# A change to a kernel

A Trainium2 kernel in raw Bass. Each change is traced through the code before it is run; then its result is given, and at the end why.

## The inputs

The reference program's inputs, by name, type and shape:

~~~text
x: float32 [3125, 128]
src: int32 [53125]
dst: int32 [53125]
edge_attr_4: float32 [53125, 4]
edge_type_64: int32 [53125]
L0_gnn_W_w: float32 [128, 128]
L0_gnn_W_b: float32 [128]
L0_gnn_a_w: float32 [4, 64]
L0_gnn_a_b: float32 [4]
L1_gnn_W: float32 [128, 128]
L2_gnn_agg_W: float32 [128, 128]
L2_gnn_agg_b: float32 [128]
L2_gnn_edge_W1: float32 [4, 128]
L2_gnn_edge_b1: float32 [128]
L2_gnn_edge_W2: float32 [128, 1]
L2_gnn_edge_b2: float32 [1]
L2_gnn_upd_W1: float32 [256, 128]
L2_gnn_upd_b1: float32 [128]
L2_gnn_upd_W2: float32 [128, 128]
L2_gnn_upd_b2: float32 [128]
L2_gnn_ln_g: float32 [128]
L2_gnn_ln_b: float32 [128]
L2_gnn_res_W: float32 [128, 128]
L3_gnn_W_self: float32 [128, 128]
L3_gnn_b_self: float32 [128]
L3_gnn_W_msg: float32 [128, 128]
L3_gnn_b_msg: float32 [128]
L3_gnn_rel_emb: float32 [64, 128]
~~~

## The kernel

This version passes the check below. Parts that the changes do not touch are left out, as marked.

~~~python
import concourse.bass as bass
from concourse import mybir
from contextlib import ExitStack
fp32 = mybir.dt.float32
bf16 = mybir.dt.bfloat16
fp32r = mybir.dt.float32r
i32 = mybir.dt.int32
ALU = mybir.AluOpType
ACT = mybir.ActivationFunctionType
AX = mybir.AxisListType.X
P = 128
F = 128
# ... lines 13 to 15 left out
ROW0 = F + H
KW = F + 2 * H
KB = 3
# ... lines 19 to 24 stand in the diff
NREL = 64
BIG = 1.0e30
PAD_DST = 1000000
# ... lines 28 to 31 left out
RBUF = 2
OBUF = 3
ABUF = 6
XBUF = 4
ACH = 5
CBUF = 6
RG = 3
RANK0 = 4096.0
def gnn_kernel(nc, ins, out):
    N = ins["x"].shape[0]
    E = ins["src"].shape[0]
    NB = -(-N // P)
    LASTR = N - (NB - 1) * P
    NN = NB * P
# ... lines 46 to 51 left out
    JN = NB + 1
    NT = NB * JN
    HT = JN // 2
    HW = HT * P
    NU = 2 * NB
    NBATCH = -(-NT // BT)
    BANKS = -(-NB // 4)
# ... lines 59 to 79 left out
    def blocks(i):
        return range(4 * i, min(4 * i + 4, NB))
    def nodes(i):
        return slice(blocks(i)[0], blocks(i)[-1] + 1)
# ... lines 84 to 87 left out
    def width(i):
        return len(blocks(i)) * P
# ... lines 90 to 98 left out
        q = [q for q in range(BANKS) if b in even(q)][0]
        return 4 * q + b - even(q)[0]
    def even_need(i):
# ... lines 102 to 107 stand in the diff
        return range(RG * g, min(RG * g + RG, NB))
    def kgroup(i):
        return range(KB * i, min(KB * i + KB, NB))
    tab = [nc.dram_tensor("tab0", (NN, ROW0), fp32, kind="Internal").ap()]
    tab += [nc.dram_tensor(f"tab{n}", (NN, F), fp32, kind="Internal").ap() for n in (1, 2, 3)]
    ndt = nc.dram_tensor("ndt", (NN, 2 * H), fp32, kind="Internal").ap()
    rows_d = nc.dram_tensor("rows_d", (2, NT * P), bf16, kind="Internal").ap()
    adj_d = nc.dram_tensor("adj_d", (BANKS, P, NB, 4 * P), bf16, kind="Internal").ap()
    crel_d = nc.dram_tensor("crel_d", (BANKS, NREL, 4 * P), fp32, kind="Internal").ap()
    rc_d = nc.dram_tensor("rc_d", (1, NN), fp32, kind="Internal").ap()
    ctx = ExitStack()
    with ctx:
        def sb(name, shape, dt=fp32):
            return ctx.enter_context(nc.sbuf_tensor(name, shape, dt))
        def sem(name):
            return ctx.enter_context(nc.semaphore(name))
# ... lines 124 to 135 left out
        ring = sb("ring", [P, 16640], bf16)
        big = sb("big", [P, 12928])
        X = sb("X", [P, NB, F])
        XT = sb("XT", [P, NN])
        T0 = sb("T0", [P, NB, ROW0])
        bias3 = T0[:, :, 0:F]
        T1_0, RC_0, AG_0, NX_0, BIG_W = 0, 3200, 6400, 9728, 12928
        T1f = big[:, T1_0:T1_0 + NN]
        T1 = T1f.rearrange("p (b f) -> p b f", f=F)
# ... lines 145 to 148 left out
        NX = big[:, NX_0:NX_0 + NN].rearrange("p (b f) -> p b f", f=F)
# ... lines 150 to 174 left out
        OH = ring[:, 0:2 * RG * OHW].rearrange("p (r i c j) -> p r i c j", r=2, i=RG, c=CW)
        CG = CW // 4
        PAIRS = ring[:, 3120:3120 + RG * OHW // 2].rearrange("p (g s j) -> p g s j", s=2, j=JN)
        QUADS = ring[:, 4000:4000 + 2 * RG * CG * JN].rearrange("p (r i g j) -> p r i g j", r=2, i=RG, g=CG)
        Wp = ring[:, 6240:6240 + 2 * PAYS * NBC].rearrange("p (b w c k t) -> p b w c k t", w=2, c=CW, k=3, t=2)
        sb2 = ring[:, 14240:14240 + 2 * RG * CW].rearrange("p (m t) -> p m t", t=2)
        LO = ring[:, 0:2 * P * CW].rearrange("p (r n c) -> p r n c", r=2, c=CW)
        Wk = ring[:, 12240:12240 + 2 * NBC].rearrange("p (b k c) -> p b k c", k=2, c=CW)
        sbm = ring[:, 13240:13240 + NBC].rearrange("p (b c) -> p b c", c=CW)
# ... lines 184 to 189 stand in the diff
        adjf = adjf_r[:, :].rearrange("p (r n) -> p r n", r=XBUF)
        identr = identr_r[:, :]
        crel = ring[:, 9472:9472 + 4 * 4 * P].bitcast(fp32).rearrange("p (r n) -> p r n", r=2)
        crelT = ring[:, 11520:11520 + 4 * CT].bitcast(fp32).rearrange("p (r n) -> p r n", r=2)
        adj3 = ring[:, 0:3 * ACH * 4 * P].rearrange("p (r k n) -> p r k n", r=3, k=ACH)
        crel3 = ring[:, 7680:7680 + 4 * 4 * P].bitcast(fp32).rearrange("p (r n) -> p r n", r=2)
        vo = sb("vo", [P, 3 * BT * (VW + P)])
        vals = vo[:, 0:3 * BT * VW].rearrange("p (r t k) -> p r t k", r=3, t=BT)
        ohd = vo[:, 3 * BT * VW:3 * BT * (VW + P)].rearrange("p (r t k) -> p r t k", r=3, t=BT)
# ... lines 199 to 219 left out
        SLr = sb("SLr", [P, 2, NT], bf16)
        SLd = vo[:, 1700:1700 + JN * BP].bitcast(bf16).rearrange("p (j b t) -> p j b t", j=JN, t=2)
        EWS = sb("EWS", [P, NT])
# ... lines 223 to 233 left out
        iota = sb("iota", [P, P])
# ... lines 235 to 297 left out
        bself = sb("bself", [P, F])
        bmsg = sb("bmsg", [P, F])
# ... lines 300 to 327 left out
        cnt = sb("cnt", [P, NB])
        rc = sb("rc", [P, NB])
        PS = ctx.enter_context(nc.psum_tensor("PS", [P, 4096], fp32))
        def bank(i):
            return PS[:, 512 * i:512 * (i + 1)]
# ... lines 333 to 396 left out
        row_in = [[sem(f"row_in{k}_{r}") for r in range(RBUF)] for k in range(2)]
        hots_src = sem("hots_src")
        hots_dst = sem("hots_dst")
        gathered_up = sem("gathered_up")
        scattered = sem("scattered")
# ... lines 402 to 404 left out
        vals_ready = sem("vals_ready")
        sums_cp = sem("sums_cp")
        hots_wide = sem("hots_wide")
        cnt_ready = sem("cnt_ready")
# ... lines 409 to 423 left out
        ohs_ready = sem("ohs_ready")
        adj_mm = sem("adj_mm")
        rel_mm = sem("rel_mm")
# ... lines 427 to 439 stand in the diff
        mm2_add = sem("mm2_add")
        silu2 = sem("silu2")
        xr = sem("xr")
# ... lines 443 to 445 left out
        up1 = sem("up1")
        up1_sum = sem("up1_sum")
        up1_act = sem("up1_act")
# ... lines 449 to 456 stand in the diff
        g_tab = sem("g_tab")
        passed = sem("passed")
        g_max = sem("g_max")
# ... lines 460 to 477 left out
        def norm_wait(eng, n, piece=2):
            eng.wait_ge(norm_act, 3 * n - 2 + piece)
            if piece:
                eng.wait_ge(norm_dve, 2 * n - 2 + piece)
        def general_of(eng):
            eng.wait_ge(gen_ready, 1)
            return eng.value_load(gen_i[0:1, 0:1], min_val=0, max_val=1)
# ... lines 485 to 487 left out
            return 2 + NCH * (gen_own(L) + 2 * NB) + (L >= 2)
        def gen_past(L):
# ... lines 490 to 495 stand in the diff
            acts = sum(1 for n in range(s + 1) if on_act(n))
            if acts:
                eng.wait_ge(wide_act, acts)
            if s + 1 - acts:
                eng.wait_ge(wide_dve, s + 1 - acts)
        def chunk_of(s):
            return s // NB * NCK + s % NB // ACH
        def chunk(n):
# ... lines 504 to 510 stand in the diff
        @block.sync
        def _(sp):
# ... lines 513 to 530 left out
            sp.dma_start(X[:, 0:HNB, :], ins["x"][0:HNB * P, :].rearrange("(b p) f -> p b f", p=P)).then_inc(x_in, 16)
            sp.dma_start(X[:, HNB:NB - 1, :], ins["x"][HNB * P:(NB - 1) * P, :].rearrange("(b p) f -> p b f", p=P)).then_inc(x_in, 16)
            sp.dma_start(X[0:LASTR, NB - 1, :], ins["x"][(NB - 1) * P:N, :]).then_inc(x_in, 16)
# ... lines 534 to 546 left out
            def row_load(k, h, sem_, to=rows):
                sp.dma_start(to[:, k, h % RBUF, :], rows_d[k:k + 1, h * HW:(h + 1) * HW].to_broadcast([P, HW])).then_inc(sem_[h % RBUF], 16)
# ... lines 549 to 565 left out
            for h in range(RBUF, NU):
                if h >= 2 * RBUF:
                    sp.wait_ge(hots_src, 2 * (h - RBUF + 1))
                row_load(0, h, row_in[0])
                row_load(1, h, row_in[1])
            general = general_of(sp)
            with sp.If(general == 1):
                sp.dma_start(tab[0].rearrange("(b p) f -> p b f", p=P), T0[:, :, :]).then_inc(g_tab, 16)
                sp.wait_ge(g_nodes, 1)
                sp.dma_start(ndt.rearrange("(b p) f -> p b f", p=P), nodeE).then_inc(g_tab, 16)
# ... lines 576 to 578 left out
            sp.dma_start(rcB, rc_d.to_broadcast([P, NN])).then_inc(rc_out, 16)
            for q in range(BANKS):
                w = even_width(q)
# ... lines 582 to 606 stand in the diff
                    n = q * NCK + i
                    c0, c1 = i * ACH, min(i * ACH + ACH, NB)
                    if n == 3:
                        norm_wait(sp, 3)
# ... lines 611 to 620 stand in the diff
            for piece, (b0_, b1_) in enumerate(PIECES):
                norm_wait(sp, 5, piece)
                b1_ = min(b1_, NB - 1)
                sp.dma_start(out[b0_ * P:b1_ * P, :].rearrange("(b p) f -> p b f", p=P), X[:, b0_:b1_, :]).then_inc(out_done, 16)
            sp.dma_start(out[(NB - 1) * P:N, :], X[0:LASTR, NB - 1, :]).then_inc(out_done, 16)
            sp.wait_ge(out_done, 16 * 4)
        @block.gpsimd
        def _(pool):
            G = nc.gpsimd
            G.iota(iota_i[:, :], pattern=[[1, P]], base=0, channel_multiplier=0).then_inc(iotas, 1)
            G.iota(m16_i[:, :], pattern=[[0, P // 16], [1, 16]], base=0, channel_multiplier=0).then_inc(iotas, 1)
            G.iota(pcol_i[:, :], pattern=[[0, 1]], base=0, channel_multiplier=1).then_inc(iotas, 1)
            G.iota(thr_i[:, :], pattern=[[P, NB]], base=0, channel_multiplier=0).then_inc(iotas, 1)
            pool.wait_ge(consts, 1)
            G.memset(attr[MAIN:P, :], 0.0).then_inc(pool_consts, 1)
            pool.wait_ge(pool_consts, 1)
            G.memset(zeros[:, :], 0.0).then_inc(pool_consts, 1)
            G.memset(onesb[:, :], 1.0).then_inc(pool_consts, 1)
            G.memset(SLc[:, :, :, :], 0.0).then_inc(pool_consts, 1)
            G.memset(attrS[:, :, ATT:ATW], 1.0).then_inc(pool_consts, 1)
            pool.wait_ge(iotas, 4)
            G.tensor_copy(IJ[:, :], iota_i[:, 1:JN + 1]).then_inc(pool_consts, 1)
            G.tensor_copy(IB, iota_i[:, 1:NB + 1].unsqueeze(2).to_broadcast([P, NB, CW])).then_inc(pool_consts, 1)
            pool.wait_ge(base_ready, 1)
            pool.wait_ge(fields_ready, 1)
            for b in range(NB):
                at = pool.value_load(cbi[0:1, b:b + 1], min_val=0, max_val=NCH - CW)
                G.tensor_copy(Wk[:, b, :, :], comb[:, 0:2, bass.ds(at, CW)])
                G.tensor_copy(Wp[:, b, 0, :, :, :], comb[:, 2:5, bass.ds(at, CW)].rearrange("p k c -> p c k").unsqueeze(3).to_broadcast([P, CW, 3, 2])).then_inc(win_cp, 1)
            pool.wait_ge(attr_tr, 4)
            G.tensor_copy(IN, iota_i[:, :].unsqueeze(2).to_broadcast([P, P, CW])).then_inc(pool_consts, 1)
            for h in range(2):
                cs = slice(16 * HALF[h][0], 16 * (HALF[h][-1] + 1))
                pool.wait_ge(ew_act, 3 * h + 2)
                G.tensor_tensor(ewr[:, cs], EW[:, cs], ewp[:, 0, cs], ALU.subtract).then_inc(ew_sub, 1)
                pool.wait_ge(ew_act, 3 * h + 3)
                pool.wait_ge(ew_sub, 2 * h + 1)
                G.tensor_tensor(ewp[:, 2, cs], ewr[:, cs], ewp[:, 1, cs], ALU.subtract).then_inc(ew_sub, 1)
                pool.wait_ge(ew_sub, 2 * h + 2)
                for b in (range(0, EARLY), range(EARLY, NB))[h]:
                    at = pool.value_load(cbi[0:1, b:b + 1], min_val=0, max_val=NCH - CW)
                    G.tensor_copy(Wp[:, b, 1, :, :, :], ewp[:, :, bass.ds(at, CW)].rearrange("p k c -> p c k").unsqueeze(3).to_broadcast([P, CW, 3, 2])).then_inc(win_ew, 1)
            pool.wait_ge(place_done, NB)
            G.memset(vals[:, :, :, ROW0:VW], 1.0).then_inc(ones_col, 1)
            general = general_of(pool)
            def sums_gather(L):
                wide = ROW0 if L == 0 else F
                kind, ago = min(L, 1), max(L - 1, 0) * NCH
                with pool.Fori(0, NCH) as c:
                    pool.wait_ge(g_idxs[kind], c + (ago + 1))
                    pool.sem_inc(passed, 1)
                    G.indirect_dma_start(g_row[:, 0:wide], None, tab[L],
                                         bass.IndirectOffsetOnAxis(ap=g_idx[:, 0:1], axis=0)).then_inc(g_got[kind], 16)
                    if L == 0:
                        G.indirect_dma_start(g_nd, None, ndt,
                                             bass.IndirectOffsetOnAxis(ap=g_dix[:, 0:1], axis=0)).then_inc(g_got[kind], 16)
                    if L == 3:
                        G.indirect_dma_start(g_rel, None, ins["rel_emb"],
                                             bass.IndirectOffsetOnAxis(ap=g_dix[:, 0:1], axis=0)).then_inc(g_got[kind], 16)
            with pool.If(general == 1):
                pool.wait_ge(g_tab, 16)
                with pool.Fori(0, NCH) as c:
                    pool.wait_ge(g_max_i, c + 1)
                    pool.sem_inc(passed, 1)
                    G.indirect_dma_start(g_row, None, tab[0],
                                         bass.IndirectOffsetOnAxis(ap=g_idx[:, 0:1], axis=0)).then_inc(g_max_got, 16)
                pool.wait_ge(g_tab, 32)
# ... lines 688 to 690 left out
                pool.wait_ge(g_self, 1)
                G.tensor_tensor(NX.rearrange("p b (h f) -> p b h f", h=H), T0[:, :, 0:F].rearrange("p b (h f) -> p b h f", h=H),
                                wself[:, :, :].unsqueeze(3).to_broadcast([P, NB, H, FH]), ALU.mult).then_inc(g_self, 1)
# ... lines 694 to 717 stand in the diff
        def turn_steps(n):
            return [m for m in (2 * (n - REST), 2 * (n - REST) + 1) if 0 <= m < BANKS]
        def key_steps(n):
# ... lines 721 to 735 left out
        def xt_wait(eng, n, i):
            if i < HBANK:
                eng.wait_ge(xt_dve, (n - 1) * HBANK + i + 1)
            else:
                eng.wait_ge(xt_act, (n - 1) * (BANKS - HBANK) + i - HBANK + 1)
        @block.scalar
        def _(act):
# ... lines 743 to 840 left out
            def slots_twice(some):
# ... lines 842 to 844 left out
                C.copy(SLr2[:, ts, :], SLr[:, 1, ts].unsqueeze(2).to_broadcast([P, n, 2])).then_inc(pairs_ready, 1)
            def hots_widened(k, turn):
                n = len(batch(k))
                act.wait_ge(hots_dst, turn * NBATCH + k + 1)
                if k >= 3:
                    act.wait_ge(scattered, turn * NT + batch_end(k - 3))
# ... lines 851 to 888 left out
            def sums_copy(b):
                act.wait_ge(scattered, (b + 1) * JN)
                C.copy(SUMS[:, b, :], bank(6 + b % 2)[:, 0:VW]).then_inc(sums_cp, 1)
            for k in range(NBATCH):
                n = len(batch(k))
                act.wait_ge(z_ready, k + 1)
                if k >= 3:
                    act.wait_ge(scattered, batch_end(k - 3))
                C.activation(vals[:, k % 3, 0:n, F:ROW0], lz[:, k % 2, 0:n, :], ACT.Exp, bias=negc[:, 0:1]).then_inc(w_ready, 1)
# ... lines 898 to 906 left out
            general = general_of(act)
# ... lines 908 to 913 left out
            def deviations(n, h):
                s = slice(*((0, HNB), (HNB, NB))[h])
                act.wait_ge(var_ready, 2 * n - 1 + h)
                C.activation(rstd[:, s], mb[:, s], ACT.Sqrt, bias=eps[:, 0:1], scale=1.0 / F).then_inc(std_ready, 1)
# ... lines 918 to 931 left out
            def split(n, src, ready):
                for i in range(BANKS + 1):
                    if i < BANKS:
                        ready(i)
                        C.copy(XP[:, nodes(i), 0, :], src[:, nodes(i), :]).then_inc(xp_top, 1)
                    if i:
                        act.wait_ge(xp_rest, BANKS * n + i)
                        C.copy(XP[:, nodes(i - 1), 1, :], AG[:, cols(i - 1)].rearrange("p (b f) -> p b f", f=F)).then_inc(xp_mid, 1)
            C.copy(SLd, SLc[:, 1, :, :].unsqueeze(3).to_broadcast([P, JN, BP, 2])).then_inc(pairs_ready, 1)
            def round_rows(n, i):
                norm_wait(act, n, piece_of(i))
                C.copy(XH[:, nodes(i), :], X[:, nodes(i), :]).then_inc(xp_top, 1)
# ... lines 944 to 946 left out
            scaled_rows(X, range(0, QNB))
            for i in range(QBANK):
                round_rows(1, i)
            scaled_rows(X, range(QNB, HNB - 4))
# ... lines 951 to 953 left out
            scaled_rows(X, ACT2)
            act.wait_ge(rc_tr, 1)
            C.copy(crow[:, :], bank(7)[0:NB, 0:P]).then_inc(rc_cp, 1)
            def rel_rows(q):
# ... lines 958 to 964 stand in the diff
                for b in range(NB):
                    s = q * NB + b
                    act.wait_ge(adj_mm, s + 1)
                    if s >= XBUF:
# ... lines 969 to 975 stand in the diff
                    if q and b == 4:
                        rel_rows(q - 1)
                act.wait_ge(rel_mm, (q + 1) * NB)
                C.copy(crelT[:, q % 2, 0:w // 2], bank(5 + q % 2)[:, 0:w // 2]).then_inc(crelT_cp, 1)
            rel_rows(BANKS - 1)
            normalise(2, X)
            copy_xt(1)
            for i in range(BANKS):
# ... lines 984 to 999 stand in the diff
            normalise(3, T1)
            normalise(4, X)
# ... lines 1002 to 1004 left out
            for s in range(BANKS * NB):
                if on_act(s):
                    to, raw = to_widen(act, s)
                    C.copy(to, raw).then_inc(wide_act, 1)
            normalise(5, X)
        @block.vector
        def _(dve):
            done = [0]
            V = nc.vector
            def link(instr):
                done[0] += 1
                instr.then_inc(dve_order, 1)
                dve.wait_ge(dve_order, done[0])
            def loose(instr):
                done[0] += 1
                instr.then_inc(dve_order, 1)
                return done[0]
# ... lines 1022 to 1026 left out
            V.memset(X[:, NB - 1, :], 0.0).then_inc(padded, 1)
# ... lines 1028 to 1036 left out
            V.tensor_scalar(edge_f[0:NG, 2, :], edge_f[0:NG, 2, :], 0.0, float(NREL - 1), ALU.max, ALU.min).then_inc(edge_cast, 1)
# ... lines 1038 to 1066 left out
            V.tensor_scalar(comb[:, 4, :], TY[:, :], -float(NREL), None, ALU.add).then_inc(fields_ready, 1)
# ... lines 1068 to 1150 left out
            link(V.tensor_scalar(ov[:, :, :], rank[:, :, :], float(P), None, ALU.is_ge))
            loose(V.scalar_tensor_tensor(lo[:, :, :], ov[:, :, :], -float(P), rank[:, :, :], ALU.mult, ALU.add))
            link(V.tensor_tensor(dg[:, :, :], sbm, IB, ALU.is_equal))
            link(V.scalar_tensor_tensor(jr[:, :, :], dg[:, :, :], float(JN), sbm, ALU.mult, ALU.subtract))
            link(V.tensor_tensor(jr[:, :, :], jr[:, :, :], ov[:, :, :], ALU.mult))
            link(V.tensor_tensor(jr2[:, :, :, :].rearrange("p b c t -> p (b c) t"),
                                 jr[:, :, :].rearrange("p b c -> p (b c)").unsqueeze(2).to_broadcast([P, NBC, 2]),
                                 sbm.rearrange("p b c -> p (b c)").unsqueeze(2).to_broadcast([P, NBC, 2]), ALU.add))
            def slot_weights(b):
                dve.wait_ge(slots_cp, b + 1)
                v = bank(5 + b % 2)[:, 3 * JN:6 * JN].rearrange("p (k j) -> p j k", k=3)
                V.tensor_reduce(EWS[:, b * JN:(b + 1) * JN], v, AX, ALU.add).then_inc(ews_done, 1)
# ... lines 1163 to 1169 stand in the diff
                n = len(batch(k))
                if k >= 3:
                    dve.wait_ge(hots_wide, turn * NBATCH + k - 2)
                t = batch(k)
                dve.wait_ge(pairs_ready, 4 if turn else 1 + (t[-1] >= (NB - 1) * JN))
                V.tensor_tensor(ohb[:, k % 3, 0:n, :].rearrange("p t (h d) -> p t h d", d=2),
                                iotab[:, :].rearrange("p (h d) -> p h d", d=2).unsqueeze(1).to_broadcast([P, n, P // 2, 2]),
                                SLr2[:, t[0]:t[-1] + 1, :].unsqueeze(2).to_broadcast([P, n, P // 2, 2]), ALU.is_equal).then_inc(hots_dst, 1)
            def first_need(h):
                return max(0, (HT * h) // BT - 4)
# ... lines 1180 to 1236 left out
            def gathered(k, c0, c1):
                n = len(batch(k))
                a = -(-n // 3)
                v = PS[:, (k % 3) * 1024:(k % 3) * 1024 + 512 * a].rearrange("p (a m) -> p a m", a=a)
                return v[:, :, 0:GW * min(n, 3)].rearrange("p a (i m) -> p a i m", m=GW)[:, :, :, c0:c1]
# ... lines 1242 to 1261 left out
            def own_group(i, step):
                if step == 0:
                    dve.wait_ge(sums_cp, blocks(i)[-1] + 1)
# ... lines 1265 to 1267 left out
            for k in range(NBATCH):
                n = len(batch(k))
                a = -(-n // 3)
                dve.wait_ge(gathered_up, batch_end(k))
                zk = z[:, k % 2, 0:n, :].rearrange("p (a i) h -> p a i h", a=a)
                V.tensor_reduce(zk, gathered(k, F, F + 4 * H).rearrange("p a i (t h) -> p a i h t", t=4), AX, ALU.add).then_inc(z_step, 1)
# ... lines 1274 to 1283 left out
                V.tensor_tensor(va[:, :, :, 0:F].rearrange("p a i (h f) -> p a i h f", h=H),
                                gathered(k, 0, F).rearrange("p a i (h f) -> p a i h f", h=H),
                                va[:, :, :, F:ROW0].unsqueeze(4).to_broadcast([P, a, n // a, H, FH]), ALU.mult).then_inc(vals_ready, 1)
# ... lines 1287 to 1292 left out
            def sums(L):
                kind, K, past = min(L, 1), gen_own(L), gen_past(L)
# ... lines 1295 to 1306 left out
                dve.wait_ge(g_step[kind], past + 2)
                with dve.Fori(0, NCH) as c:
                    m = dve.snap(c * (K + 2 * NB))
                    if L == 0:
                        V.tensor_scalar(g_dcl, SD[:, 1, bass.ds(c, 1)], float(N - 1), None, ALU.min).then_inc(g_step[kind], 1)
# ... lines 1312 to 1343 left out
            general = general_of(dve)
# ... lines 1345 to 1383 left out
            V.reciprocal(rc[:, :], rc[:, :]).then_inc(cnt_ready, 1)
# ... lines 1385 to 1404 left out
            def normalise(dst, *steps):
# ... lines 1406 to 1420 left out
                def scale(h):
# ... lines 1422 to 1442 left out
            def split(n, src):
                def low(i):
                    dve.wait_ge(xp_mid, BANKS * (n - 1) + i + 1)
                    V.tensor_tensor(XP[:, nodes(i), 2, :], AG[:, cols(i)].rearrange("p (b f) -> p b f", f=F), XP[:, nodes(i), 1, :], ALU.subtract).then_inc(xp_low, 1)
                for i in range(BANKS):
                    dve.wait_ge(xp_top, BANKS * n + i + 1)
                    V.tensor_tensor(AG[:, cols(i)].rearrange("p (b f) -> p b f", f=F), src[:, nodes(i), :], XP[:, nodes(i), 0, :], ALU.subtract).then_inc(xp_rest, 1)
# ... lines 1450 to 1452 left out
            def set_hots(q, j, buf):
# ... lines 1454 to 1460 left out
                V.tensor_tensor(buf[:, 2 * OH1:2 * OH1 + CT].rearrange("p (n b) -> p n b", b=4), IN1[:, P - NREL:P, :],
                                d[:, 2, :].unsqueeze(1).to_broadcast([P, NREL, 4]), ALU.is_equal).then_inc(ohs_ready, 1)
# ... lines 1463 to 1468 left out
            for q in range(BANKS):
                if q >= 2:
                    dve.wait_ge(rel_mm, (q - 1) * NB)
                if q:
                    set_hots(q, NB, ohx[:, q % 2, :])
                for b in range(NB):
                    s = q * NB + b
                    if s >= 3:
                        dve.wait_ge(rel_mm, s - 2)
                    set_hots(q, b, ohs[:, s % 3, :])
                    if q == 0:
                        for i in range(BANKS):
                            if b == min(1 + i, NB - 1):
                                dve.wait_ge(xp_top, i + 1)
                                V.tensor_tensor(XL[:, nodes(i), :], X[:, nodes(i), :], XH[:, nodes(i), :].bitcast(fp32), ALU.subtract).then_inc(xp_rest, 1)
# ... lines 1484 to 1493 left out
            for i in range(BANKS):
                dve.wait_ge(mm2, i + 1)
                V.tensor_tensor(NX[:, nodes(i), :], psum4(i), bagg[:, :].unsqueeze(1).to_broadcast([P, len(blocks(i)), F]), ALU.add).then_inc(mm2_add, 1)
            split(1, T1)
            for i in range(BANKS):
                dve.wait_ge(silu2, i + 1)
                dve.wait_ge(xr, i + 1)
                V.tensor_tensor(NX[:, nodes(i), :], psum4(i), bu2[:, :].unsqueeze(1).to_broadcast([P, len(blocks(i)), F]), ALU.add).then_inc(xr_add, 1)
            loose(V.tensor_tensor(X[:, :, :], X[:, :, :], lnb[:, :].unsqueeze(1).to_broadcast([P, NB, F]), ALU.add))
            def sums_out2(q):
                dve.wait_ge(scattered, NT + JN * (blocks(q)[-1] + 1))
# ... lines 1505 to 1507 left out
            def sums_at(k):
                return [q for q in range(BANKS) if k == (JN * (blocks(q)[-1] + 1) - 1) // BT + 3]
# ... lines 1510 to 1512 left out
            for k in range(NBATCH):
                n = len(batch(k))
                a = -(-n // 3)
                if k:
                    for h in units_at(k):
# ... lines 1518 to 1527 stand in the diff
                if (JN * (blocks(q)[-1] + 1) - 1) // BT + 3 >= NBATCH:
                    sums_out2(q)
            with dve.If(general == 1):
# ... lines 1531 to 1538 left out
            def add_update(i):
                dve.wait_ge(up2, i + 1)
                return loose(V.tensor_tensor(NX[:, nodes(i), :], psum4(i), NX[:, nodes(i), :], ALU.add))
            for i in range(2):
                hidden_sum(i)
            normalise(T1, hidden_ahead, add_update, stats)
            def add_xb(i):
                dve.wait_ge(g_done, i + 1)
                return loose(V.tensor_tensor(NX[:, nodes(i), :], T1[:, nodes(i), :], X[:, nodes(i), :], ALU.add))
            normalise(X, add_xb, stats)
            for i in range(BANKS):
# ... lines 1550 to 1556 stand in the diff
                V.tensor_tensor(NX[:, nodes(i), :], psum4(i), bias3[:, nodes(i), :], ALU.add).then_inc(xr_add, 1)
            def sums_out3(q):
                dve.wait_ge(acc, BANKS + q + 1)
                V.tensor_tensor(AG[:, even_cols(q)], bank(6 + q % 2)[:, 0:even_width(q)], rcB[:, even_cols(q)], ALU.mult).then_inc(ag_ready, 1)
            for s in range(BANKS * NB):
                if not on_act(s):
                    to, raw = to_widen(dve, s)
# ... lines 1564 to 1570 stand in the diff
            settle()
            with dve.If(general == 1):
                sums(3)
            def add_message(i):
                dve.wait_ge(post, BANKS + i + 1)
                return loose(V.tensor_tensor(NX[:, nodes(i), :], psum4(i), NX[:, nodes(i), :], ALU.add))
            normalise(X, add_message, stats)
        @block.tensor
        def _(pe):
# ... lines 1580 to 1627 left out
            def rank_sums(b):
# ... lines 1629 to 1632 left out
                to = bank(5 + b % 3)
# ... lines 1634 to 1687 left out
            def slot_rows(q):
                n = len(blocks(q)) * JN
                pe.wait_ge(slots_cp, blocks(q)[-1] + 1)
# ... lines 1691 to 1695 left out
            def keys(i):
# ... lines 1697 to 1701 left out
                for k, b in enumerate(kgroup(i)):
                    to = bank(i % 4)[:, k * KW:(k + 1) * KW]
# ... lines 1704 to 1753 left out
            def spot(k, i):
                return (k % 3) * 1024 + 512 * (i // 3) + GW * (i % 3)
            def gather0(k):
                if k >= 3:
                    pe.wait_ge(vals_ready, k - 2)
                for i, t in enumerate(batch(k)):
                    h, l = t // HT, t % HT
                    pe.wait_ge(hots_src, 2 * h + 2)
                    to = spot(k, i)
# ... lines 1763 to 1793 left out
            def sums(L):
                kind, K, past = min(L, 1), gen_own(L), gen_past(L)
# ... lines 1796 to 1802 left out
                with pe.Fori(0, NCH) as c, pe.Fori(0, NB) as w:
                    m = pe.snap(c * (K + 2 * NB) + w * 2)
                    pe.wait_ge(g_step[kind], m + (past + K + 3))
# ... lines 1806 to 1809 left out
                pe.wait_ge(g_step[kind], past + gen_total(L))
            general = general_of(pe)
# ... lines 1812 to 1820 left out
            pe.wait_ge(cnt_ready, 1)
            T.transpose(bank(7)[0:NB, 0:P], rc[:, :], ident[:, :]).then_inc(rc_tr, 1)
            def build(s):
                q, b = s // NB, s % NB
                if b == 0:
                    pe.wait_ge(ohs_ready, q * JN + 2)
# ... lines 1827 to 1830 left out
                pe.wait_ge(ohs_ready, q * JN + b + 2)
# ... lines 1832 to 1850 left out
                o.then_inc(rel_mm, 1)
# ... lines 1852 to 1859 left out
            def apply1(s):
# ... lines 1861 to 1867 left out
                to = bank(3 + q % 2)
# ... lines 1869 to 1916 left out
                pe.wait_ge(xr_add, i + 1)
                T.matmul(PS[:, cols(i)], Wu1[:, 0, :], XT[:, cols(i)], start=True, stop=True).then_inc(upx, 1)
            pe.wait_ge(upx_cp, BANKS)
# ... lines 1920 to 1931 stand in the diff
                    o.then_inc(gathered_up, 1)
# ... lines 1933 to 1938 stand in the diff
                    if j == 0 and b % 4 == 0 and q >= 2:
                        pe.wait_ge(ag_ready, 1 * BANKS + q - 1)
                    T.matmul(bank(6 + q % 2)[:, (b % 4) * P:(b % 4 + 1) * P], vals[:, k % 3, i, 0:F], ohd[:, k % 3, i, :],
                             start=j == 0, stop=j == JN - 1).then_inc(scattered, 1)
            gather2(0)
            gather2(1)
            for k in range(NBATCH):
                if k + 2 < NBATCH:
                    gather2(k + 2)
                scatter2(k)
            with pe.If(general == 1):
# ... lines 1950 to 1966 left out
            for q in range(BANKS):
                w = even_width(q)
                to = bank(6 + q % 2)
                if q >= 2:
                    pe.wait_ge(ag_ready, 2 * BANKS + q - 1)
                for b in range(NB):
                    s = q * NB + b
                    widened(pe, s)
# ... lines 1975 to 1981 stand in the diff
            dense(post, lambda i: pe.wait_ge(ag_ready, 2 * BANKS + (even_need(i) if i < 6 else BANKS)), [(AG, WmT[:, :])])
_INS = {'x': 'x', 'src': 'src', 'dst': 'dst', 'attr': 'edge_attr_4', 'typ': 'edge_type_64',
        'W_w': 'L0_gnn_W_w', 'W_b': 'L0_gnn_W_b', 'a_w': 'L0_gnn_a_w', 'a_b': 'L0_gnn_a_b', 'W1': 'L1_gnn_W',
# ... lines 1985 to 2004 left out
~~~

## The check

Each version is built for the chip and then run in the instruction-level simulator with its race detector on. The run must end, and the outputs must be finite and agree with the reference within bounds. A version can fail by a data race, a semaphore race, a deadlock, NaN or inf, wrong values, a read of memory that it has not written, or a refusal by the build. The simulator fills memory that was never written with NaN and refuses most reads of bytes that still belong to an earlier tile.

## Change 1, to the kernel above

~~~diff
--- before.py
+++ after.py
@@ -19,6 +19,8 @@
 VW = ROW0 + 1
 GW = 160
 BT = 6
+FAR = 2
+GBUF = 4
 ATT = 96
 ATK = ATT + 3
 ATW = ATK + 1
@@ -102,6 +104,16 @@
         return 1 + [q for q in range(BANKS) if blocks(i)[-1] in even(q)][0]
     def batch(k):
         return range(BT * k, min(BT * k + BT, NT))
+    def near(k):
+        return batch(k)[:BT - FAR] if len(batch(k)) == BT else batch(k)
+    def far(k):
+        return batch(k)[len(near(k)):]
+    def near_until(t):
+        return sum(1 for k in range(NBATCH) for n in near(k) if n < t)
+    def far_batches(k):
+        return sum(1 for n in range(k + 1) if len(far(n)))
+    def far_uses(k):
+        return sum(1 for n in range(k % 3, k + 1, 3) if len(far(n)))
     def source(t):
         return t % JN if t % JN < NB else t // JN
     def trio(g):
@@ -184,6 +196,8 @@
         IB = ring[:, 13740:13740 + NBC].rearrange("p (b c) -> p b c", c=CW)
         OH1 = 128 * 4
         CT = NREL * 4
+        far_row = ring[:, 3328:3328 + 2 * NT].bitcast(i32)
+        far_sum = ring[:, 4640:4640 + 2 * NT].bitcast(fp32)
         ohs = ring[:, 0:3 * (2 * OH1 + CT)].rearrange("p (r n) -> p r n", r=3)
         ohx = ring[:, 3840:3840 + 2 * (2 * OH1 + CT)].rearrange("p (r n) -> p r n", r=2)
         adj = ring[:, 6400:6400 + ABUF * 4 * P].rearrange("p (r n) -> p r n", r=ABUF)
@@ -427,13 +441,13 @@
         adj_cp = sem("adj_cp")
         adjf_cp = sem("adjf_cp")
         identr_ready = sem("identr_ready")
-        adj_out = [sem(f"adj_out{n}") for n in range(ABUF)]
+        adj_io = [sem(f"adj_io{n}") for n in range(ABUF)]
         applied = sem("applied")
         acc = sem("acc")
         crel_cp = sem("crel_cp")
         crel_tr = sem("crel_tr")
         crelT_cp = sem("crelT_cp")
-        crel_out = [sem(f"crel_out{n}") for n in range(2)]
+        crel_io = [sem(f"crel_io{n}") for n in range(2)]
         ag_ready = sem("ag_ready")
         post = sem("post")
         mm2 = sem("mm2")
@@ -449,8 +463,10 @@
         up2 = sem("up2")
         g_done = sem("g_done")
         bias3_step = sem("bias3_step")
-        adj_in = [sem(f"adj_in{n}") for n in range(CBUF)]
-        crel_in = [sem(f"crel_in{n}") for n in range(2)]
+        rows2_out = sem("rows2_out")
+        far_step = sem("far_step")
+        far_in = [sem(f"far_in{n}") for n in range(3)]
+        far_ready = sem("far_ready")
         wide_act = sem("wide_act")
         wide_dve = sem("wide_dve")
         out_done = sem("out_done")
@@ -490,6 +506,10 @@
             return sum(gen_total(n) for n in range(1, L))
         def batch_end(k):
             return min(BT * (k + 1), NT)
+        def adj_stored(r):
+            return 16 * len(range(r, BANKS * NB, ABUF))
+        def crel_stored(r):
+            return 16 * len(range(r, BANKS, 2))
         def on_act(s):
             return s % 2 == 0
         def widened(eng, s):
@@ -504,7 +524,7 @@
             return adj3[:, n % CBUF, :, :] if n % CBUF < 3 else adj3v[:, n % CBUF - 3, :, :]
         def to_widen(eng, s):
             n = chunk_of(s)
-            eng.wait_ge(adj_in[n % CBUF], 16 * (n // CBUF + 1))
+            eng.wait_ge(adj_io[n % CBUF], adj_stored(n % CBUF) + 16 * (n // CBUF + 1))
             eng.wait_ge(applied, NB * BANKS + max(0, s - XBUF + 1))
             w = even_width(s // NB)
             return adjf[:, s % XBUF, 0:w], chunk(n)[:, s % NB % ACH, 0:w]
@@ -582,25 +602,26 @@
                 for b in range(NB):
                     s = q * NB + b
                     sp.wait_ge(adj_cp, s + 1)
-                    sp.dma_start(adj_d[q][:, b, 0:w], adj[:, s % ABUF, 0:w]).then_inc(adj_out[s % ABUF], 16)
+                    sp.dma_start(adj_d[q][:, b, 0:w], adj[:, s % ABUF, 0:w]).then_inc(adj_io[s % ABUF], 16)
                 sp.wait_ge(crel_cp, q + 1)
-                sp.dma_start(crel_d[q][:, 0:w], crel[0:NREL, q % 2, 0:w]).then_inc(crel_out[q % 2], 16)
+                sp.dma_start(crel_d[q][:, 0:w], crel[0:NREL, q % 2, 0:w]).then_inc(crel_io[q % 2], 16)
             with sp.If(general == 1):
                 norm_wait(sp, 1)
                 sp.dma_start(tab[1].rearrange("(b p) f -> p b f", p=P), X[:, :, :]).then_inc(g_tab, 16)
             for r in range(ABUF):
-                sp.wait_ge(adj_out[r], 16 * len(range(r, BANKS * NB, ABUF)))
+                sp.wait_ge(adj_io[r], adj_stored(r))
             for r in range(2):
-                sp.wait_ge(crel_out[r], 16 * len(range(r, BANKS, 2)))
+                sp.wait_ge(crel_io[r], crel_stored(r))
             sp.wait_ge(applied, BANKS * NB)
-            with sp.If(general == 1):
-                sp.wait_ge(silu2, BANKS)
-                sp.dma_start(tab[2].rearrange("(b p) f -> p b f", p=P), T1).then_inc(g_tab, 16)
             for h in range(NU):
                 if h >= RBUF:
                     sp.wait_ge(hots_src, 2 * NU + h - RBUF + 1)
                 row_load(0, h, row_in[0])
-            sp.wait_ge(gathered_up, 2 * NT)
+                if h == RBUF - 1:
+                    for i in range(BANKS):
+                        sp.wait_ge(silu2, i + 1)
+                        sp.dma_start(tab[2].rearrange("(b p) f -> p b f", p=P)[:, nodes(i), :], T1[:, nodes(i), :]).then_inc(rows2_out, 16)
+            sp.wait_ge(gathered_up, NT + near_until(NT))
             for q in range(BANKS):
                 w = even_width(q)
                 for i in range(NCK):
@@ -611,10 +632,10 @@
                     if n >= CBUF:
                         m = n - CBUF
                         widened(sp, m // NCK * NB + min(m % NCK * ACH + ACH, NB) - 1)
-                    sp.dma_start(chunk(n)[:, 0:c1 - c0, 0:w], adj_d[q][:, c0:c1, 0:w]).then_inc(adj_in[n % CBUF], 16)
+                    sp.dma_start(chunk(n)[:, 0:c1 - c0, 0:w], adj_d[q][:, c0:c1, 0:w]).then_inc(adj_io[n % CBUF], 16)
                 if q >= 2:
                     sp.wait_ge(acc, BANKS + q - 1)
-                sp.dma_start(crel3[0:NREL, q % 2, 0:w], crel_d[q][:, 0:w]).then_inc(crel_in[q % 2], 16)
+                sp.dma_start(crel3[0:NREL, q % 2, 0:w], crel_d[q][:, 0:w]).then_inc(crel_io[q % 2], 16)
             with sp.If(general == 1):
                 norm_wait(sp, 4)
                 sp.dma_start(tab[3].rearrange("(b p) f -> p b f", p=P), X[:, :, :]).then_inc(g_tab, 16)
@@ -694,24 +715,32 @@
             with pool.If(general == 1):
                 pool.wait_ge(g_tab, 48)
                 sums_gather(1)
-            pool.wait_ge(cnt_ready, 1)
-            for i in range(BANKS):
-                s = nodes(i)
-                n = len(blocks(i))
-                pool.wait_ge(gathered_up, NT + NT * (i + 1) // (BANKS + 2))
-                G.tensor_tensor(bias3[:, s, :], cnt[:, s].unsqueeze(2).to_broadcast([P, n, F]),
-                                bmsg[:, :].unsqueeze(1).to_broadcast([P, n, F]), ALU.mult).then_inc(bias3_step, 1)
-                pool.wait_ge(bias3_step, 2 * i + 1)
-                G.tensor_tensor(bias3[:, s, :], bias3[:, s, :], bself[:, :].unsqueeze(1).to_broadcast([P, n, F]), ALU.add).then_inc(bias3_step, 1)
+            pool.wait_ge(rel_mm, BANKS * NB)
+            pool.wait_ge(ohs_ready, BANKS * JN)
+            G.iota(far_row, pattern=[[0, NB], [P, JN]], base=P, channel_multiplier=0).then_inc(far_step, 1)
+            pool.wait_ge(far_step, 1)
+            G.iota(far_row.rearrange("p (b j) -> p b j", j=JN)[:, :, NB], pattern=[[P, NB]], base=P, channel_multiplier=0).then_inc(far_step, 1)
+            pool.wait_ge(far_step, 2)
+            G.tensor_tensor(far_sum, far_row, SLr[:, 0, :], ALU.add).then_inc(far_step, 1)
+            pool.wait_ge(far_step, 3)
+            G.tensor_scalar(far_row, far_sum, float(NN - 1), None, ALU.min).then_inc(far_step, 1)
+            pool.wait_ge(far_step, 4)
+            pool.wait_ge(rows2_out, 16 * BANKS)
+            for k in range(NBATCH):
+                if len(far(k)):
+                    if k >= 3:
+                        pool.wait_ge(scattered, NT + batch_end(k - 3))
+                    for t in far(k):
+                        G.indirect_dma_start(vals[:, k % 3, t - BT * k, 0:F], None, tab[2],
+                                             bass.IndirectOffsetOnAxis(ap=far_row[:, t:t + 1], axis=0)).then_inc(far_in[k % 3], 16)
             with pool.If(general == 1):
-                pool.wait_ge(g_tab, 64)
                 sums_gather(2)
             for i in range(BANKS):
                 norm_wait(pool, 3, piece_of(i))
                 G.tensor_tensor(T1[:, nodes(i), :], T1[:, nodes(i), :],
                                 lng[:, :].unsqueeze(1).to_broadcast([P, len(blocks(i)), F]), ALU.mult).then_inc(g_done, 1)
             with pool.If(general == 1):
-                pool.wait_ge(g_tab, 80)
+                pool.wait_ge(g_tab, 64)
                 sums_gather(3)
         KEY0 = REST - (-BANKS // 2)
         NSTEP = max(NB + 3, KEY0 + KGROUPS + 2)
@@ -958,7 +987,7 @@
                 w = even_width(q)
                 act.wait_ge(crel_tr, q + 1)
                 if q >= 2:
-                    act.wait_ge(crel_out[q % 2], 16 * (q // 2))
+                    act.wait_ge(crel_io[q % 2], 16 * (q // 2))
                 C.copy(crel[0:NREL, q % 2, 0:w], bank(7)[0:NREL, 0:w]).then_inc(crel_cp, 1)
             for q in range(BANKS):
                 w = even_width(q)
@@ -969,7 +998,7 @@
                         act.wait_ge(applied, s - XBUF + 1)
                     C.copy(adjf[:, s % XBUF, 0:w], bank(s % 3)[:, 0:w]).then_inc(adjf_cp, 1)
                     if s >= ABUF:
-                        act.wait_ge(adj_out[s % ABUF], 16 * (s // ABUF))
+                        act.wait_ge(adj_io[s % ABUF], 16 * (s // ABUF))
                     C.copy(adj[:, s % ABUF, 0:w], bank(s % 3)[:, 0:w]).then_inc(adj_cp, 1)
                     if q == 0 and b % 2 == 0 and HBANK - 1 + b // 2 < BANKS:
                         round_rows(1, HBANK - 1 + b // 2)
@@ -984,16 +1013,30 @@
                 act.wait_ge(mm2_add, i + 1)
                 C.activation(T1[:, nodes(i), :], NX[:, nodes(i), :], ACT.Silu).then_inc(silu2, 1)
             split(1, T1, lambda i: act.wait_ge(silu2, i + 1))
-            with act.If(general == 1):
-                act.wait_ge(g_tab, 64)
+            act.wait_ge(rows2_out, 16 * BANKS)
             for i in range(BANKS):
                 act.wait_ge(upx, i + 1)
                 act.wait_ge(xp_rest, BANKS + i + 1)
                 C.activation(T1f[:, cols(i)], PS[:, cols(i)], ACT.Identity, bias=bu1[:, 0:1]).then_inc(upx_cp, 1)
             act.wait_ge(upx, BANKS)
             slots_twice(range(0, NB))
+            def far_scaled(k):
+                if len(far(k)):
+                    act.wait_ge(far_in[k % 3], 16 * FAR * far_uses(k))
+                    for t in far(k):
+                        v = vals[:, k % 3, t - BT * k, 0:F]
+                        o = C.activation(v, v, ACT.Copy, scale=EWS[:, t:t + 1])
+                    o.then_inc(far_ready, 1)
+            act.wait_ge(cnt_ready, 1)
             for k in range(NBATCH):
                 hots_widened(k, 1)
+                if k:
+                    far_scaled(k - 1)
+                if k < NB:
+                    o = C.activation(bias3[:, k, :], bmsg[:, :], ACT.Copy, scale=cnt[:, k:k + 1])
+                    if k == NB - 1:
+                        o.then_inc(bias3_step, 1)
+            far_scaled(NBATCH - 1)
             for i in range(BANKS):
                 act.wait_ge(up1_sum, i + 1)
                 C.activation(T1f[:, cols(i)], T1f[:, cols(i)], ACT.Silu).then_inc(up1_act, 1)
@@ -1163,7 +1206,8 @@
             def edge_hots(h, k, turn):
                 dve.wait_ge(row_in[k][h % RBUF], 16 * ((turn * NU + h) // RBUF + 1))
                 if h >= OBUF:
-                    dve.wait_ge(gathered_up, turn * NT + (h - OBUF + 1) * HT)
+                    past = (h - OBUF + 1) * HT
+                    dve.wait_ge(gathered_up, NT + near_until(past) if turn else past)
                 raw = rows0 if turn == 0 and h < RBUF else rows
                 V.tensor_scalar(ohT[:, k, h % OBUF, :], raw[:, k, h % RBUF, :], pcolm[:, 0:1], None, ALU.is_equal).then_inc(hots_src, 1)
             def dst_hots(k, turn):
@@ -1518,10 +1562,11 @@
                         edge_hots(h, 0, 1)
                 if k + 1 < NBATCH:
                     dst_hots(k + 1, 1)
-                dve.wait_ge(gathered_up, NT + batch_end(k))
-                t = batch(k)
-                V.tensor_tensor(vals[:, k % 3, 0:n, 0:F].rearrange("p (a i) f -> p a i f", a=a), gathered(k, 0, F),
-                                EWS[:, t[0]:t[-1] + 1].rearrange("p (a i) -> p a i", a=a).unsqueeze(3).to_broadcast([P, a, n // a, F]), ALU.mult).then_inc(vals_ready, 1)
+                t = near(k)
+                n = len(t)
+                dve.wait_ge(gathered_up, NT + near_until(t[-1] + 1))
+                V.tensor_tensor(vals[:, k % 3, 0:n, 0:F], bank(k % GBUF)[:, 0:n * F].rearrange("p (i f) -> p i f", f=F),
+                                EWS[:, t[0]:t[-1] + 1].unsqueeze(2).to_broadcast([P, n, F]), ALU.mult).then_inc(vals_ready, 1)
                 for q in sums_at(k):
                     sums_out2(q)
             for q in range(BANKS):
@@ -1550,7 +1595,7 @@
                 dve.wait_ge(xp_top, 2 * BANKS + i + 1)
                 V.tensor_tensor(XL3[:, nodes(i), :], X[:, nodes(i), :], XH[:, nodes(i), :].bitcast(fp32), ALU.subtract).then_inc(xp_rest, 1)
             copy_xt(2)
-            dve.wait_ge(bias3_step, 2 * BANKS)
+            dve.wait_ge(bias3_step, 1)
             norm_wait(dve, 4)
             for i in range(BANKS):
                 dve.wait_ge(xr, BANKS + i + 1)
@@ -1564,7 +1609,9 @@
                     V.tensor_copy(to, raw).then_inc(wide_dve, 1)
                 if s == 8:
                     dve.wait_ge(xr_add, 2 * BANKS)
-                    loose(V.tensor_tensor(NX[:, :, :], NX[:, :, :], X[:, :, :], ALU.add))
+                    link(V.tensor_tensor(NX[:, :, :], NX[:, :, :], X[:, :, :], ALU.add))
+                if s == 24:
+                    loose(V.tensor_tensor(NX[:, :, :], NX[:, :, :], bself[:, :].unsqueeze(1).to_broadcast([P, NB, F]), ALU.add))
                 if s >= NB and s % NB == 4:
                     sums_out3(s // NB - 1)
             sums_out3(BANKS - 1)
@@ -1920,12 +1967,12 @@
             pe.wait_ge(xp_low, BANKS)
             pe.wait_ge(xp_mid, BANKS)
             def gather2(k):
-                if k >= 3:
-                    pe.wait_ge(vals_ready, NBATCH + k - 2)
-                for i, t in enumerate(batch(k)):
+                if k >= GBUF:
+                    pe.wait_ge(vals_ready, NBATCH + k - GBUF + 1)
+                for i, t in enumerate(near(k)):
                     h, l = t // HT, t % HT
                     pe.wait_ge(hots_src, 2 * NU + h + 1)
-                    to = spot(k, i)
+                    to = 512 * (k % GBUF) + i * F
                     for part in range(3):
                         o = T.matmul(PS[:, to:to + F], ohT[:, 0, h % OBUF, l * P:(l + 1) * P], XP[:, source(t), part, :],
                                      start=part == 0, stop=part == 2)
@@ -1933,6 +1980,8 @@
             def scatter2(k):
                 pe.wait_ge(hots_wide, NBATCH + k + 1)
                 pe.wait_ge(vals_ready, NBATCH + k + 1)
+                if len(far(k)):
+                    pe.wait_ge(far_ready, far_batches(k))
                 for i, t in enumerate(batch(k)):
                     b, j = t // JN, t % JN
                     q = b // 4
@@ -1975,7 +2024,7 @@
                     for part, xs in enumerate((XH, XL3)):
                         o = T.matmul(to[:, 0:w], xs[:, b, :], adjf[:, s % XBUF, 0:w], start=b == 0 and part == 0, stop=False, skip_group_check=True)
                     o.then_inc(applied, 1)
-                pe.wait_ge(crel_in[q % 2], 16 * (q // 2 + 1))
+                pe.wait_ge(crel_io[q % 2], crel_stored(q % 2) + 16 * (q // 2 + 1))
                 T.matmul(to[:, 0:w], rel[:, :], crel3[0:NREL, q % 2, 0:w], start=False, stop=True, skip_group_check=True).then_inc(acc, 1)
             with pe.If(general == 1):
                 sums(3)
~~~

### Trace

1. Hunks in order.
 - Constants: FAR=2, GBUF=4.
 - Helpers near/far/near_until/far_batches/far_uses.
 - far_row is ring[3328:3328+2*NT] as i32; far_sum is ring[4640:4640+2*NT] as fp32.
 - adj_out/adj_in merge into adj_io, crel_out/crel_in into crel_io. New semaphores: rows2_out, far_step, far_in[3], far_ready.
 - Sync: tab[2] is always stored, in seven pieces; the wait before the adj3 chunk loads becomes `sp.wait_ge(gathered_up, NT + near_until(NT))`.
 - Pool: the bias3 work goes; index building and indirect gathers into vals come in; the last g_tab wait drops to 64.
 - Scalar: waits on rows2_out, scales the far tiles, builds bias3.
 - Vector: near tiles only, from bank(k % 4); bself is added to NX at s==24.
 - Tensor: gather2 does near tiles, scatter2 waits far_ready, and the last apply waits crel_io.

2. Numbers. The big offsets give NN=3200 (T1_0=0, RC_0=3200), so NB=25, JN=26, NT=650, HT=13, NU=50, BANKS=7, NBATCH=109. Batch 108 has tiles 648 and 649: it is short, so near is the whole batch and far is empty. Full batch k has near 6k..6k+3 and far 6k+4, 6k+5. near_until(650) = 108*4+2 = 434, the number of gathered_up increments that gather2 makes.

3. PSUM. Does a near batch fit a bank? `to = 512 * (k % GBUF) + i * F` with i up to 3 ends at column 512. Gather k=4 reuses bank 0 after vals_ready NBATCH+1, which is batch 0 read by Vector. Scatter uses banks 6 and 7. Before the loop, `pe.wait_ge(upx_cp, BANKS)` frees the banks that upx filled. Closed.

4. Near writes of vals. Vector writes vals[k%3] after gathered_up for batch k. The Tensor loop issues gather2(k+2) before scatter2(k), so gather2(k) follows scatter2(k-3). The Trainium skill, in its TensorE page, states that matmuls complete in program order, so slot k%3 is free by then.

5. Far semaphores. Batch 0 adds 32 to far_in[0], and Scalar waits 16*2*1 = 32. Batch 3 adds 32 more, issued after scattered covers batch 0, whose scatter needed far_ready; the counts cannot mix. Batch 107 uses far_in[2] for the 36th time: 1152 in all, which the wait matches. far_ready totals 108, and scatter2(108) skips the wait. Counts agree.

6. Deadlock around Scalar? At trip k it runs hots_widened(k), needing scattered through k-3, then far_scaled(k-1), whose gather needs scattered through k-4. scatter2(k-1) needs far_ready for k-1, which no later scatter precedes. Vector's edge_hots at h=3 asks NT+near_until(13): tiles 0-3, 6-9 and 12, which is 9, and gather2 reaches them in order. No cycle appears.

7. Merged adj_io. Sync waits `adj_stored(r)` for every r before any load increments the same semaphore. Scalar's earlier waits 16*(s//6) precede its own adj copies, which adj_cp hands to Sync before the last stores. The load thresholds start from adj_stored(r). crel_io has the same shape, and Tensor's new wait adds crel_stored. These close.

8. tab[2] and g_tab. Seven stores of 16 reach 112 = 16*BANKS, awaited by Pool before gathering and by Scalar before T1f is overwritten. The g_tab increments are now tab0, ndt, tab1, tab3: 16, 32, 48, 64, matching the last wait. Row loads 0 and 1 need no silu2, and silu2 needs no later row load.

9. Creation of far_row. Its bytes overlap ohs (0:3840) and ohx (3840:6400). Pool waits rel_mm BANKS*NB and ohs_ready BANKS*JN = 182; the last ordinary build wait, q=6 b=24, is also 156+26 = 182. Each Pool index step waits on far_step of the previous one. The placement of rows and ohT in ring is left out, so overlap with them is not judged.

10. End of far_row's life. What else writes ring[3328:4628]? `adj3 = ring[:, 0:3 * ACH * 4 * P]` gives slots 0:2560, 2560:5120 and 5120:7680. Chunk 1 (q=0, i=1, blocks 5..9) fills slot 1. Its fifth block starts at 2560+4*512 = 4608. far_row[:, 640] sits at 3328+1280 = 4608, and [:, 647] at 4622:4624. So chunk 1 overwrites the indices of the far tiles of batches 106 (640, 641) and 107 (646, 647).

11. Is that load ordered after those gathers? Sync's loads 0 to 2 follow only the wait for 434 near increments; the norm_wait is under `if n == 3`. The last increment comes from gather2(108). Tensor issues it just before scatter2(106) and after scatter2(105). So it proves far_ready for batches through 105, and vals_ready through near batch 105.

12. Could something else prove batches 106 and 107? Pool issues 107 after scattered through batch 104, which starts it but does not finish it. far_in for 106 and 107 is awaited only by Scalar's far_scaled, needed first by scatter2(106) and scatter2(107), both after the gather that releases Sync. Vector's near work does not consult the far tiles. No edge leads from Pool's last four gathers to Sync's chunk 1.

13. Does the old form explain the gap? It waited 2*NT when every tile was gathered by matmul, and nothing in ring was read by a DMA. The new offset reader lies outside that count. The Trainium skill's DMA page says nothing orders separate DMAs but the completion semaphore; same-queue order would not help, and here the issuers are Pool and Sync.

14. Remaining places. bias3 is written by Scalar with cnt as scale, and Vector's wait of 1 follows its last write by Scalar's strict FIFO. bself is added by a linked then loose Vector operation, ahead of `settle()`. The activation with an EWS scale column is a legal [P,1] operand.

15. Weighing. The printed waits close the semaphore counts, PSUM reuse and vals reuse. The one open place is chunk 1's write over far_row[:, 640:648] while Pool's gathers for batches 106 and 107 may still read their offsets. No order exists on any schedule, so a race detector should report it even if timing happens to be kind. The forecast is a data race in SBUF; wrong rows would be the later symptom.

Verdict before the run: it fails with a data race (chance of passing: 21 in 100).

### Result

The version was refused by the build.

~~~text
AssertionError: tensor_tensor on nc.gpsimd: add with in0 dt.int32, in1 dt.bfloat16 and out dt.float32 has no Pool-engine datapath: with a floating-point out the Pool engine runs only pow, or add, subtract and mult on floating-point inputs (neuron-cc: NCC_IBIR766 "the Pool engine only supports pow/add/subtract/mult for float TensorTensor", or NCC_IXCG966 / NCC_IXCG083 when in0 is a 32- or 64-bit integer); use nc.vector.tensor_tensor
  line 2052, in kernel: gnn_kernel(nc, args, out)
  line 648, in gnn_kernel: @block.gpsimd
  line 724, in _: G.tensor_tensor(far_sum, far_row, SLr[:, 0, :], ALU.add).then_inc(far_step, 1)
~~~

## Trying a fix

The build refuses line 724, the new Pool add `G.tensor_tensor(far_sum, far_row, SLr[:, 0, :], ALU.add)`: in0 is int32 because `far_row` is an i32 view, in1 is the bf16 `SLr`, and the out `far_sum` is fp32. As the message puts it, with a floating-point out Pool adds only floating-point inputs; here in0 is a 32-bit integer. The trace missed this. A repair must convert the indices first; a Pool `tensor_copy` into `far_sum`, then an add in place, keeps the work on its engine, with every later `far_step` count raised by one. The message's `nc.vector.tensor_tensor` would need new cross-engine waits. Steps 10 to 12 also hold: chunk 1 can overwrite `far_row` before Pool's gathers of batches 106 and 107 finish. Sync therefore also waits for all 108 `far_ready` increments, each following completed gathers.

~~~diff
--- before.py
+++ after.py
@@ -623,4 +623,5 @@
                         sp.dma_start(tab[2].rearrange("(b p) f -> p b f", p=P)[:, nodes(i), :], T1[:, nodes(i), :]).then_inc(rows2_out, 16)
             sp.wait_ge(gathered_up, NT + near_until(NT))
+            sp.wait_ge(far_ready, far_batches(NBATCH - 1))
             for q in range(BANKS):
                 w = even_width(q)
@@ -722,8 +723,10 @@
             G.iota(far_row.rearrange("p (b j) -> p b j", j=JN)[:, :, NB], pattern=[[P, NB]], base=P, channel_multiplier=0).then_inc(far_step, 1)
             pool.wait_ge(far_step, 2)
-            G.tensor_tensor(far_sum, far_row, SLr[:, 0, :], ALU.add).then_inc(far_step, 1)
+            G.tensor_copy(far_sum, far_row).then_inc(far_step, 1)
             pool.wait_ge(far_step, 3)
+            G.tensor_tensor(far_sum, far_sum, SLr[:, 0, :], ALU.add).then_inc(far_step, 1)
+            pool.wait_ge(far_step, 4)
             G.tensor_scalar(far_row, far_sum, float(NN - 1), None, ALU.min).then_inc(far_step, 1)
-            pool.wait_ge(far_step, 4)
+            pool.wait_ge(far_step, 5)
             pool.wait_ge(rows2_out, 16 * BANKS)
             for k in range(NBATCH):
~~~

Both inputs of the add are now floating point, and the indices, at most 3200, are exact in fp32. The five `far_step` counts follow each other. Sync's wait for 108 cannot close a cycle, since all second-turn row loads precede it. What remains open is whether Pool accepts the `min` with an int32 out, and any race around left-out buffers that the refusal hid. Passing is somewhat more likely than not. Chance of passing: 60 in 100.

The patched version passed the check.

The pass confirms that Pool builds the converted add and the minimum with an int32 out, and that the five `far_step` counts complete; the patched version was not run on a chip. The conversion cures the refusal. The `far_ready` wait was not tested alone. With it the chunk loads also wait for the last far tiles to be scaled. Converting the indices was not the only possible repair, as "must convert" suggests: the message itself names the add on Vector.

## Why change 1 failed

The rule that decides the case is the message's own: a Pool add with a floating-point output needs floating-point inputs. The Trainium skill's GPSIMD page describes an exact integer add only where both inputs and the output share one 32-bit integer dtype, which does not apply here. The Pool arithmetic that the change removed at this place used only `cnt`, `bmsg`, `bself` and `bias3`, all float32.

On a chip. The build refuses this version, so no program exists and nothing reaches a chip.

The trace in hindsight. Step 9 missed the fault. It covered the instruction with "Each Pool index step waits on far_step of the previous one", checking order and bytes but not the operand dtypes. Step 14 tested operand legality only for the Scalar activation. Comparing the printed dtypes beside the add would have raised the question, and the GPSIMD page's condition for the integer add would have shown that it was not met. Step 15's "The one open place" was therefore false, and a build refusal comes before any race. Step 13's "nothing in ring was read by a DMA" is also too broad: `adj` and `crel` are slices of `ring`, and Sync stored both with `dma_start` in the old form, so it can hold only for the later gather phase, after the `adj_out` and `crel_out` waits. Its remark that same-queue order would not help is too broad as well: within one ring, a later packet's write comes after an earlier packet's read. That decides nothing here, because Pool and Sync issue on different queues and nothing is ordered across engines.

The race of steps 10 to 12 holds on a recount of the printed lines: `far_row[:, 640]` begins at ring column 4608, where the fifth block of chunk 1 begins, and the 434th near increment does not show that the far gathers of batches 106 and 107 are done. No run showed it, because the build stopped first. The patched version closes it: `sp.wait_ge(far_ready, far_batches(NBATCH - 1))` holds the chunk loads until 108 increments, each made by Scalar after its `far_in` wait.

To carry over. When a change adds elementwise arithmetic on the Pool engine, write down the dtype of every input and of the output, through each bitcast, before tracing its order. By the message's rule, a `tensor_tensor` add, subtract or mult there with a floating-point output needs floating-point inputs, and the build refuses it when in0 is a 32- or 64-bit integer.
